# A change to a kernel

A Trainium2 kernel in raw Bass. Each change is traced through the code before it is run; then its result is given, and at the end why.

## The inputs

From the reference program:

~~~python
kernel_name = 'mk_gnn_resnorm_d4_gnn_r32_c984d5'
~~~

The reference program's inputs, by name, type and shape:

~~~text
x: float32 [3125, 32]
src: int32 [100000]
dst: int32 [100000]
edge_type_86: int32 [100000]
L0_gnn_weight: float32 [16, 32, 32]
L0_gnn_w_comp: float32 [86, 16]
L0_gnn_self_loop_weight: float32 [32, 32]
L0_gnn_A1_w: float32 [32, 32]
L0_gnn_A1_b: float32 [32]
L0_gnn_A2_w: float32 [32, 32]
L0_gnn_A2_b: float32 [32]
L0_gnn_rel_emb: float32 [86, 32]
L2_gnn_attn_w: float32 [64]
~~~

## The kernel

This version passes the check below. Parts that the changes do not touch are left out, as marked.

~~~python
from contextlib import ExitStack
from math import sqrt
import concourse.bass as bass
from concourse import mybir
F32, I32 = mybir.dt.float32, mybir.dt.int32
I8, BF16, F16, FP8, U8 = mybir.dt.int8, mybir.dt.bfloat16, mybir.dt.float16, mybir.dt.float8e4, mybir.dt.uint8
ALU, ACT, AX = mybir.AluOpType, mybir.ActivationFunctionType, mybir.AxisListType
P = 128
NODES, FEAT = 3125, 32
BLOCKS = -(-NODES // P)
NODES_PAD = BLOCKS * P
EDGES = 100000
TILES = -(-EDGES // P)
# ... lines 14 to 24 left out
SLOTS = 4
GROUPS = -(-TILES // SLOTS)
WINDOW = SLOTS * P
GROUPED = GROUPS * WINDOW
# ... lines 29 to 34 left out
DUO = 2
DUOS = GROUPS // DUO
WIDE = DUO * SLOTS
LINE = 4
LINES = GROUPS // LINE
LINE_DUOS = LINE // DUO
LINE_BUFS = 3
BATCH = 4
BATCHES = GROUPS // BATCH
BATCH_DUOS = BATCH // DUO
AHEAD = 11
SIDES = 14
PAGES = 5
DELAY = 2
ROW_PAGES = 6
STORE_DELAY = SIDES + 10
LINE_ROWS = 98
LINE_GROUPS = GROUPS // LINE_ROWS
# ... lines 53 to 79 stand in the diff
FIRST_SIDES = FIRST_STORED * P // PAGE - 1
MIXES = BASES + 1
# ... lines 82 to 84 left out
assert QUARTERS * PER_QUARTER == BASES
# ... lines 86 to 88 left out
PROJ = 2 * FEAT + SCORED
PROJ_AT, PROJ_PER_BANK = 100, 5
assert LINES * LINE == GROUPS == BATCHES * BATCH and PAIRS <= BANK and LINE_ROWS * LINE_GROUPS == GROUPS
assert DUOS * DUO == GROUPS and LINE_DUOS * DUO == LINE and BATCH_DUOS * DUO == BATCH == LINE and PICKED[-1] < DUOS
ADJ_COLS = BLOCKS * P
# ... lines 94 to 118 left out
class Chain:
    def __init__(self, eng, sem):
        self.eng, self.sem, self.count, self.loops = eng, sem, 0, []
    def value(self):
        total = self.count
        for var, per_turn, _, _ in self.loops:
            total = var * per_turn + total
        return total
    def link(self, instruction):
        self.step(instruction)
        self.wait()
# ... lines 130 to 136 left out
    def leave(self):
        _, per_turn, turns, start = self.loops.pop()
        assert self.count - start == per_turn, (self.count - start, per_turn)
        self.count = start + turns * per_turn
class Carver:
    def __init__(self, whole, words):
        self.whole, self.words, self.at = whole, words, 0
    def cut(self, cols, dt=F32, n=P, n0=0):
        size = {F32: 4, I32: 4, BF16: 2, F16: 2, FP8: 1, U8: 1}[dt]
        words = -(-cols * size // 4)
        ap = self.whole[n0:n0 + n, self.at:self.at + words]
        self.at += words
        assert self.at <= self.words, (self.at, self.words)
        return (ap if dt == F32 else ap.bitcast(dt))[:, 0:cols]
def gnn(nc, x_pad, edges, src_cols, pick_rows, dst_cols, next_cols, bases, dst_rows_in, rel_rows_in, a1_rows, a2_rows, rel_emb_cols,
         weight, w_comp, w_comp_t, self_loop, a1_t, a2_t, rel_emb, attn_w, out):
    ctx = ExitStack()
    with ctx:
        def sb(name, shape, dt=F32):
            return ctx.enter_context(nc.sbuf_tensor(name, shape, dt))
        def sem(name):
            return ctx.enter_context(nc.semaphore(name))
        feat_table = nc.dram_tensor("feat_table", [NODES_PAD, ROW], F32, kind="Internal").ap()
        dst_table = nc.dram_tensor("dst_table", [NODES_PAD, FEAT], F32, kind="Internal").ap()
# ... lines 161 to 167 stand in the diff
        dst_rows = sb("dst_rows", [P, BLOCKS, FEAT])
        agg = sb("agg", [P, BLOCKS, FEAT + 1])
        work = sb("work", [P, BLOCKS, FEAT])
        stat = sb("stat", [P, 4, BLOCKS])
        src_norm = sb("src_norm", [P, BLOCKS])
        dst_norm = sb("dst_norm", [P, BLOCKS])
        aggT = sb("aggT", [P, NODES_PAD])
        a12 = sb("a12", [FEAT + 1, PROJ])
        a1_n = sb("a1_n", [FEAT, SCORED])
        a2_n = sb("a2_n", [FEAT, SCORED])
        rel_emb_t = sb("rel_emb_t", [FEAT, RELS])
        sl = sb("sl", [FEAT, FEAT])
        attn = sb("attn", [P, 2 * FEAT])
        mix = sb("mix", [P, MIX_COLS, FEAT])
        rel_side = sb("rel_side", [RELS, REL_COLS])
        ident = sb("ident", [P, P])
        ones = sb("ones", [P, P])
        eps = sb("eps", [P, 1])
        spare = sb("spare", [P, 1])
        pair_no = sb("pair_no", [P, HOTS * BLOCKS], F16)
# ... lines 188 to 194 stand in the diff
        ADJ_WORDS = -(-BLOCKS * ADJ_COLS // 4)
        adj_words = sb("adj_words", [P, ADJ_WORDS])
        adj = adj_words[:, :].bitcast(FP8)[:, 0:BLOCKS * ADJ_COLS].rearrange("p (b n) -> p b n", b=BLOCKS)
        adj_bytes = adj_words[:, :].bitcast(U8)[:, 0:BLOCKS * ADJ_COLS].rearrange("p (b n) -> p b n", b=BLOCKS)
        old = Carver(adj_words, ADJ_WORDS)
# ... lines 200 to 202 left out
        lastT = old.cut(NODES_PAD, n=FEAT)
# ... lines 204 to 206 left out
        last_no, last_src = old.cut(BLOCKS, I32), old.cut(BLOCKS, I32)
        zeros = old.cut(BANK)
# ... lines 209 to 230 stand in the diff
        prep.at = stay.at
# ... lines 232 to 237 stand in the diff
        row_of = bad_words.bitcast(I32).rearrange("p (g k) -> p g k", k=SLOTS)
        carried = prep.cut(GROUPS)
        rel_line, dst_line = [prep.cut(LINE_GROUPS * WINDOW, I32, n=LINE_ROWS) for _ in range(2)]
        line_parts = prep.cut(2 * LINE_GROUPS * WINDOW, BF16, n=LINE_ROWS).rearrange("p (j e) -> p j e", j=2)
        q_whole, q_rest = [prep.cut(BLOCKS * SCORED).rearrange("p (b c) -> p b c", b=BLOCKS) for _ in range(2)]
        rel_parts = prep.cut(3 * REL_COLS, BF16, n=RELS).rearrange("p (j c) -> p j c", j=3)
        rel_rest = prep.cut(REL_COLS, n=RELS)
# ... lines 245 to 250 stand in the diff
        lines = sweep.cut(LINE_BUFS * LINE * WINDOW, BF16, n=SIDE).rearrange("p (h e) -> p h e", h=LINE_BUFS)
        score, weight_e = [sweep.cut(2 * WIDE).rearrange("p (h k) -> p h k", h=2) for _ in range(2)]
        dst_hot = sweep.cut(2 * LINE * SLOTS * HOTS, BF16).rearrange("p (h k d) -> p h k d", h=2, d=HOTS)
# ... lines 254 to 258 left out
        picked = sweep.cut(WIDE * PICK_WIDE * FEAT)
# ... lines 260 to 265 left out
        nothing = sweep.cut(DUO * PAGE * MIX_COLS, BF16, n=1)
        square_sums = sweep.cut(GROUPS)
        COUNTS, FETCHED, MIXED, PICK_AT_BANK, SMALL = [bank * BANK for bank in (0, 2, 4, 6, 7)]
        MOVED = MIXED + BANK + BANK - FEAT
        dense = Carver(arena, ARENA)
        dense.at = GROUPS * SLOTS + GROUPS + 1
        parts = dense.cut(2 * BLOCKS * (PARTS + 1), F16).rearrange("p (s b c) -> p s b c", s=2, b=BLOCKS)
        restart = dense.cut(BLOCKS * FEAT).rearrange("p (b f) -> p b f", b=BLOCKS)
        keep, unscale, last_keep = dense.cut(BLOCKS), dense.cut(BLOCKS), dense.cut(BLOCKS)
        s_src, s_dst, least, level, top = [dense.cut(BLOCKS) for _ in range(5)]
# ... lines 276 to 278 left out
        score_row = dense.cut(NODES_PAD)
        scaled = dense.cut(2 * BLOCKS * SOFT).rearrange("p (e b c) -> p e b c", e=2, b=BLOCKS)
        soft_parts = dense.cut(BLOCKS * 4 * SOFT, F16).rearrange("p (b h e c) -> p b h e c", b=BLOCKS, h=2, e=2)
        NODE_WORDS = NODES_PAD // 4
# ... lines 283 to 292 left out
        kept.at = ARENA - NODES // 4 - 1 - (PIECES + 1) * BLOCKS
# ... lines 294 to 302 left out
        ps = ctx.enter_context(nc.psum_tensor("ps", [P, 8 * BANK], F32))
# ... lines 304 to 310 left out
        def proj_blocks(n, first, last):
            banks = ps[:, n * BANK:n * BANK + PROJ_PER_BANK * PROJ_AT].rearrange("p (b c) -> p b c", c=PROJ_AT)
            return banks[:, :, first:last]
# ... lines 314 to 332 left out
        parts_split, first_parts_stored, parts_stored = sem("parts_split"), sem("first_parts_stored"), sem("parts_stored")
        rows_made, rows_stored = sem("rows_made"), sem("rows_stored")
        bad_counted, bad_summed = sem("bad_counted"), sem("bad_summed")
        flag_ready = sem("flag_ready")
        gathered = [sem(f"gathered_{u}") for u in range(AHEAD)]
# ... lines 338 to 345 stand in the diff
        squared, counts_out, counts_copied = sem("squared"), sem("counts_out"), sem("counts_copied")
        score_ready, weight_ready = sem("score_ready"), sem("weight_ready")
# ... lines 348 to 382 left out
        lastT_out, lastT_ready, current_out = sem("lastT_out"), sem("lastT_ready"), sem("current_out")
        root_in, root_out = sem("root_in"), sem("root_out")
# ... lines 385 to 391 stand in the diff
        TABLES = {P_REL: 2, P_SUM: 3, P_MAX: 5, P_SOFT: 6, P_OUTDEG: 6, P_PROP: 7}
# ... lines 393 to 401 left out
        def load_lines(eng, c):
            of, h = slice(c * LINE * WINDOW, (c + 1) * LINE * WINDOW), c % LINE_BUFS
            eng.dma_start(lines[0:RELS, h, :], line_table[0:1, of].to_broadcast([RELS, LINE * WINDOW]))\
               .then_inc(line_in[h], 16)
            eng.dma_start(lines[RELS:SIDE, h, :], line_table[1:2, of].to_broadcast([PAGE, LINE * WINDOW]))\
# ... lines 407 to 409 left out
        def _(sp):
            sp.dma_start(src_t, src_cols).then_inc(src_loaded, 16)
            for to, of in ((dst_t, dst_cols.rearrange("p (g k) -> p g k", k=SLOTS)),
                           (next_t, next_cols.rearrange("p (g k) -> p g k", k=SLOTS)), (base_t, bases),
                           (dst_line, dst_rows_in), (rel_line, rel_rows_in)):
                sp.dma_start(to, of).then_inc(edges_loaded, 16)
            loads = [(a12[:, 0:FEAT], a1_t), (a12[:, FEAT:2 * FEAT], a2_t),
# ... lines 417 to 419 left out
                     (attn[:], attn_w.to_broadcast([P, 2 * FEAT]))]
# ... lines 421 to 425 left out
            assert len(loads) == LOADS
            for dst, src in loads:
                sp.dma_start(dst, src).then_inc(inputs_loaded, 16)
# ... lines 429 to 436 stand in the diff
            sp.wait_ge(parts_split, 1)
            by_block = dst_parts.rearrange("(b p) (j c) -> p b j c", p=P, j=3)
# ... lines 439 to 444 stand in the diff
                    base = sp.value_load(base_t[0:1, g:g + 1], min_val=0, max_val=NODES_PAD - PAGE)
# ... lines 446 to 448 left out
                    sp.dma_start(agg_table[bass.ds(base, PAGE), :], agg_rows[n * PAGE:(n + 1) * PAGE, c % ROW_PAGES, :])\
# ... lines 450 to 460 stand in the diff
                        sp.wait_ge(parts_stored, 16)
                    base = sp.value_load(base_t[0:1, g:g + 1], min_val=0, max_val=NODES_PAD - PAGE)
                    sp.dma_start(side[RELS:SIDE, g % SIDES].rearrange("d j c -> d (j c)"),
                                 dst_parts[bass.ds(base, PAGE), :]).then_inc(side_in[g % SIDES], 16)
# ... lines 465 to 470 left out
                for g in range(GROUPS - STORE_DELAY, GROUPS):
                    store_rows(g)
                sp.wait_ge(rows_paged, 16 * GROUPS)
                sp.dma_start(agg[:, EARLY:BLOCKS - 1, 0:FEAT],
                             agg_table[EARLY * P:(BLOCKS - 1) * P, :].rearrange("(b p) f -> p b f", p=P)).then_inc(agg_loaded, 16)
                last = rows_of(BLOCKS - 1)
                sp.dma_start(agg[0:last, BLOCKS - 1, 0:FEAT], agg_table[(BLOCKS - 1) * P:NODES, :]).then_inc(agg_loaded, 16)
            def run_dense():
                by_block = out.rearrange("(b p) f -> p b f", p=P)
                for nth, (b0, b1) in enumerate(((0, EARLY), (EARLY, BLOCKS))):
# ... lines 481 to 483 left out
            def run_general():
                sp.dma_start(feat_table.rearrange("(b p) c -> p b c", p=P), rows[:]).then_inc(rows_stored, 16)
                for to, of in ((rel_rows[:, 0:FEAT], rel_emb), (wc, w_comp_t), (wb, weight)):
                    sp.dma_start(to, of).then_inc(embedding_in, 16)
# ... lines 488 to 511 left out
        def _(pool):
            def numbers(to, pattern, base, step):
                pool.iota(to, pattern=pattern, base=base, channel_multiplier=step,
                          allow_small_or_imprecise_dtypes=True).then_inc(constants_made, 1)
            numbers(pair_no[:], [[1, HOTS * BLOCKS]], 0, 0)
# ... lines 517 to 523 stand in the diff
                               pattern=[[-1, P]], channel_multiplier=1).then_inc(constants_made, 1)
            def gather(to, table, index, done):
# ... lines 526 to 537 left out
            def run_sweep():
                for d in range(AHEAD, DUOS):
# ... lines 540 to 582 left out
        def _(pe):
            pe.wait_ge(x_loaded, 16)
            pe.wait_ge(constants_made, CONSTANTS)
# ... lines 586 to 605 left out
            def run_sweep():
                pe.wait_ge(sweep_cleared, 1)
                def fetch(d):
# ... lines 609 to 613 left out
                    for k in range(WIDE):
                        g = d * DUO + k // SLOTS
                        if k % SLOTS == 0:
                            pe.wait_ge(side_in[g % SIDES], 16 * (g // SIDES + 1))
# ... lines 618 to 623 left out
                def count(g):
                    k0 = g % DUO * SLOTS
                    if k0 == 0:
                        pe.wait_ge(pairs_ready, g // DUO + 1)
# ... lines 628 to 644 left out
                def clear_mixed(at):
                    n = DUO * PAGE * MIX_COLS
                    nc.tensor.matmul(ps[:, at:at + n], nothing[:, 0:P], nothing[:, 0:n], start=True, stop=False)
                def mix_product(at, r, first, width, rows_of_slot, factors, last):
                    m0, m1 = r * PER_QUARTER, (r + 1) * PER_QUARTER if r < QUARTERS - 1 else MIXES
                    to = ps[r * FEAT:(r + 1) * FEAT, at + first * MIX_COLS:at + (first + width) * MIX_COLS]
                    return nc.tensor.matmul(to.rearrange("p (d m) -> p d m", m=MIX_COLS)[:, :, 0:m1 - m0], rows_of_slot,
                                            factors[:, :, m0:m1], start=False, stop=last, tile_position=(0, r * FEAT))
                def sum_mixed(d):
                    pe.wait_ge(mixed_ready, d + 1)
                    at, h, u = MIXED + d % 2 * BANK, d % 2, d % AHEAD
                    for k in range(WIDE):
                        first = k // SLOTS * PAGE + STARTS[k % SLOTS]
                        width = HOTS if k == SLOTS - 1 else WIDTH
# ... lines 659 to 661 left out
                    if d + 1 < DUOS:
                        if d >= 1:
                            pe.wait_ge(sumsT_copied, d)
                        if d % BATCH_DUOS == 0 and d >= BATCH_DUOS:
                            pe.wait_ge(moved_copied, d // BATCH_DUOS)
# ... lines 667 to 671 left out
                def times_bases(c):
                    pe.wait_ge(sumsT_copied, (c + 1) * BATCH_DUOS)
                    for m in range(MIX_COLS):
# ... lines 675 to 689 stand in the diff
                                                  stop=(j == PICK_DEEP - 1 and t == 1 and k % SLOTS == SLOTS - 1))
                    mm.then_inc(pick_used, 1)
                clear_mixed(MIXED)
                fetch(0)
                for g in range(DUO):
                    count(g)
                for d in range(DUOS):
                    if d + 1 < DUOS:
                        fetch(d + 1)
                        for g in range((d + 1) * DUO, (d + 2) * DUO):
                            count(g)
# ... lines 701 to 707 stand in the diff
                nc.tensor.matmul(ps[:, SMALL:SMALL + 1], ones[:], flag_parts[:, 0:1], start=True, stop=True)\
                  .then_inc(flags_summed, 1)
            def run_dense():
# ... lines 711 to 714 left out
                def first_propagation():
                    last_block = BLOCKS - 1
                    def first_products(j, first, last):
                        for b in range(first, last):
# ... lines 719 to 731 left out
                def neighbour_sum(before, half, cols):
                    parts_before = before - SETS + len(halves)
                    for n in range(SETS):
# ... lines 735 to 738 left out
                        for first, last in spans:
# ... lines 740 to 856 left out
        def _(act):
# ... lines 858 to 865 left out
            for nth, c in enumerate(range(0, NODES_PAD, BANK)):
                w = min(BANK, NODES_PAD - c)
                act.wait_ge(xT_out, nth + 1)
                a.copy(xT[0:FEAT, c:c + w], ps[0:FEAT, c:c + w]).then_inc(xT_ready, 1)
            for n in range(BLOCKS // PROJ_PER_BANK):
                act.wait_ge(projected, n + 1)
                last = a.copy(q_whole[:, n * PROJ_PER_BANK:(n + 1) * PROJ_PER_BANK, :], proj_blocks(n, 2 * FEAT, PROJ))
            last.then_inc(q_made, 1)
            for n in range(BLOCKS // PROJ_PER_BANK):
                own = slice(n * PROJ_PER_BANK, (n + 1) * PROJ_PER_BANK)
# ... lines 876 to 886 stand in the diff
                    act.wait_ge(counts_out, g + 1)
                    at = COUNTS + g % 2 * BANK
                    a.activation(squares, ps[:, at:at + PAIRS], ACT.Square, saturate=False,
                                 accum_out=square_sums[:, g:g + 1])\
                     .then_inc(squared, 1)
                    if g >= PAGES:
                        act.wait_ge(pages_moved, g - PAGES + 1)
                    a.activation(pages[:, g % PAGES], ps[:, at:at + PAIRS].rearrange("p (d b) -> p b d", d=PAGE), ACT.Copy,
                                 saturate=False).then_inc(counts_copied, 1)
                    act.wait_ge(squared, g + 1)
                def copy_sums(d):
                    act.wait_ge(mixed_used, d + 1)
                    c, n = d // BATCH_DUOS, d % BATCH_DUOS
# ... lines 900 to 902 left out
                    a.copy(sumsT[:, c % 2, :, n * DUO * PAGE:(n + 1) * DUO * PAGE],
                           ps[:, at:at + DUO * PAGE * MIX_COLS].rearrange("p (d m) -> p m d", m=MIX_COLS))\
                     .then_inc(sumsT_copied, 1)
                def copy_moved(c):
                    act.wait_ge(moved_out, c + 1)
                    if c >= ROW_PAGES:
                        act.wait_ge(rows_paged, 16 * BATCH * (c - ROW_PAGES + 1))
                    a.copy(agg_rows[:, c % ROW_PAGES, :], ps[0:BATCH * PAGE, MOVED:MOVED + FEAT]).then_inc(moved_copied, 1)
                def move_page(g):
                    base = act.value_load(base_t[0:1, g:g + 1], min_val=0, max_val=NODES_PAD - PAGE)
                    act.wait_ge(counts_copied, g + 1)
                    if g >= 1:
                        act.wait_ge(pages_moved, g)
                    a.activation(adj_bytes[:, :, bass.ds(base, PAGE)], page_bytes[:, g % PAGES], ACT.Copy)\
                     .then_inc(pages_moved, 1)
                PIECES_FROM = [-(-(final_after(PIECE * (e + 1)) + 1) // DUO) for e in range(PIECES)]
                assert all(at + BLOCKS <= until for at, until in zip(PIECES_FROM, PIECES_FROM[1:] + [DUOS]))
                def count_piece(n):
# ... lines 921 to 924 left out
                        act.wait_ge(pieces_out, n)
# ... lines 926 to 933 stand in the diff
                    if d >= 1:
                        copy_sums(d - 1)
                    c = d // LINE_DUOS
# ... lines 937 to 951 stand in the diff
                def root(nth, b0=0, b1=BLOCKS):
                    act.wait_ge(d_root_in, nth)
                    a.activation(stat[:, 2, b0:b1], stat[:, 1, b0:b1], ACT.Sqrt, bias=eps[:], scale=1.0 / FEAT)\
                     .then_inc(d_root_out, 1)
                def out_degrees(first, last):
                    for b in range(first, last):
# ... lines 958 to 970 left out
                def copy_score_row(first, last):
                    for c in range(first, last):
# ... lines 973 to 1030 left out
        def _(dve):
# ... lines 1032 to 1069 left out
            link(v.tensor_tensor(carried, dst_t[:, :, SLOTS - 1], next_base, ALU.is_equal))
            last_off = dst_off[:, :, SLOTS - 1]
            link(v.scalar_tensor_tensor(out=bad[:, :, SLOTS - 1], in0=last_off, scalar=float(WIDTH), in1=carried,
                                        op0=ALU.is_ge, op1=ALU.is_gt))
            for k in range(SLOTS - 1):
                link(v.tensor_scalar(bad[:, :, k], dst_off[:, :, k], float(PAIR_DSTS[k]), None, ALU.is_ge))
            link(v.scalar_tensor_tensor(out=bad, in0=dst_t, scalar=float(NODES), in1=bad, op0=ALU.is_lt, op1=ALU.mult))
            link(v.tensor_reduce(flag_parts[:, 1:2], bad, AX.XY, ALU.max))
            link(v.tensor_scalar(bad, dst_off, 0.0, None, ALU.is_lt))
            link(v.tensor_reduce(flag_parts[:, 2:3], bad, AX.XY, ALU.max))
            link(v.tensor_tensor(bad, dst_t, next_t, ALU.is_gt))
            link(v.tensor_reduce(flag_parts[:, 3:4], bad, AX.XY, ALU.max))
            link(v.tensor_tensor(bad[:, :, 0], dst_t[:, :, SLOTS - 2], next_base, ALU.is_equal))
            link(v.tensor_reduce(flag_parts[:, 4:5], bad[:, 0:GROUPS - 1, 0], AX.X, ALU.max))
            link(v.tensor_tensor(bad[:, :, 0], next_base, own_base, ALU.subtract))
            link(v.tensor_scalar(bad[:, :, 1], bad[:, :, 0], float(PAGE), None, ALU.is_gt))
            link(v.tensor_reduce(flag_parts[:, 5:6], bad[:, 0:GROUPS - 1, 1], AX.X, ALU.max))
            link(v.tensor_scalar(flag_parts[:, 6:7], base_t[:, 0:1], 0.0, None, ALU.is_gt))
            link(v.tensor_scalar(flag_parts[:, 7:8], base_t[:, GROUPS - 1:GROUPS], float(NODES - PAGE), None, ALU.is_lt))
# ... lines 1089 to 1095 left out
            link(v.scalar_tensor_tensor(out=last_off, in0=carried, scalar=0.0, in1=last_off,
                                        op0=ALU.is_equal, op1=ALU.mult))
            link(v.scalar_tensor_tensor(out=last_off, in0=carried, scalar=float(WIDTH), in1=last_off,
                                        op0=ALU.mult, op1=ALU.add))
            by_slot = src_t.rearrange("p (g k) -> p g k", k=SLOTS)
            dve.wait_ge(src_loaded, 16)
# ... lines 1102 to 1111 stand in the diff
            link(v.tensor_scalar(next_no[:], hot_no[:], 1.0, None, ALU.add))
            dve.wait_ge(pick_loaded, 16)
# ... lines 1114 to 1116 left out
            link(v.tensor_tensor(pick_codes, pick_high, pick_line, ALU.add))
            dve.sem_inc(codes_made, 1)
            link(v.tensor_scalar(pick_of, block_of, PICK_WIDE - 1, None, ALU.bitwise_and))
            for first, every, at in PICK_SETS:
                own = pick_of.rearrange("p g k -> p (g k)")
                own = own[:, PICKED[first] * WIDE:].rearrange("p (d k) -> p d k", k=WIDE)[:, ::at]
                for w in range(PICK_WIDE):
                    link(v.tensor_scalar(pick_mask[:, first::every, :, w], own, float(w), 1.0 / PICK_SCALE,
                                         ALU.is_equal, ALU.mult))
            dve.wait_ge(x_loaded, 16)
            link(v.memset(x_parts[:, :, BLOCKS:PICK_DEEP * PICK_WIDE, :], 0.0))
# ... lines 1128 to 1135 left out
            link(v.tensor_copy(side[0:RELS], rel_parts.unsqueeze(1).to_broadcast([RELS, SIDES, 3, REL_COLS])))
# ... lines 1137 to 1150 left out
            def run_sweep():
                chain = Chain(dve, sweep_steps)
# ... lines 1153 to 1158 stand in the diff
                    h = c % LINE_BUFS
                    dve.wait_ge(line_in[h], 32 * (c // LINE_BUFS + 1))
                    own = lines[:, h, :]
                    v.tensor_scalar(own, own, side_no[0:SIDE, 1:2], None, ALU.is_equal).then_inc(lines_ready, 1)
# ... lines 1163 to 1169 stand in the diff
                def make_rows(d):
                    n = [P, WIDE, P // 2, 2]
                    v.tensor_tensor(row_hot[:, d % 2].rearrange("p k (v i) -> p k v i", i=2),
                                    row_no[:].rearrange("p (v i) -> p v i", i=2).unsqueeze(1).to_broadcast(n),
                                    slots_of(row_twice, d).rearrange("p g k i -> p (g k) i").unsqueeze(2).to_broadcast(n),
                                    ALU.is_equal)
                def make_pairs(d, k0, k1):
                    if k0 == 0 and d >= 2:
                        dve.wait_ge(pairs_used, (d - 1) * DUO)
                    for k in range(k0, k1):
                        n = PAIR_DSTS[k % SLOTS] * BLOCKS
                        last = v.tensor_scalar(pair_hot[:, d % 2, k, 0:n], pair_no[:, 0:n],
                                               pair_of[:, d * DUO + k // SLOTS, k % SLOTS:k % SLOTS + 1], None, ALU.is_equal)
                    if k1 == WIDE:
                        last.then_inc(pairs_ready, 1)
# ... lines 1185 to 1197 left out
                def make_last(d):
# ... lines 1199 to 1201 left out
                    v.tensor_tensor(mixed[:, d % 2, :, :, BASES], next_no[:].unsqueeze(1).to_broadcast(n),
                                    slots_of(last_off_1, d).rearrange("p g k -> p (g k)").unsqueeze(2).to_broadcast(n),
                                    ALU.is_equal)
                def weigh(d):
                    at = d % LINE_DUOS * WIDE
                    dve.wait_ge(weight_ready, d + 1)
                    step(v.scalar_tensor_tensor(out=weighted,
                                                in0=weight_e[:, d % 2, :].unsqueeze(2).to_broadcast([P, WIDE, HOTS]), scalar=0.0,
                                                in1=dst_hot[:, d // LINE_DUOS % 2, at:at + WIDE, :], op0=ALU.max, op1=ALU.mult))
                def make_mixed(d):
                    chain.wait()
                    n = [P, WIDE, HOTS, BASES]
# ... lines 1214 to 1229 stand in the diff
                    dve.wait_ge(pick_used, PICK_DEEP * (c + 1))
                    n = [P, WIDE * PICK_WIDE, FEAT]
                    step(v.tensor_tensor(picked.rearrange("p (w f) -> p w f", f=FEAT),
                                         ps[:, PICK_AT_BANK:PICK_AT_BANK + WIDE * PICK_WIDE * FEAT]
                                         .rearrange("p (w f) -> p w f", f=FEAT),
                                         pick_mask[:, c].rearrange("p k w -> p (k w)").unsqueeze(2).to_broadcast(n), ALU.mult))
                def add_halves():
                    half = PICK_WIDE // 2
                    chain.wait()
                    dve.sem_inc(pick_read, 1)
                    step(v.tensor_tensor(picked_of[:, :, 0:half], picked_of[:, :, 0:half], picked_of[:, :, half:PICK_WIDE], ALU.add))
# ... lines 1241 to 1244 left out
                make_dst_hot(0)
                make_rows(0)
# ... lines 1247 to 1253 stand in the diff
                        make_pairs(d + 1, 0, 3)
                    scores_of(d)
# ... lines 1256 to 1264 left out
                        make_pairs(d + 1, 6, WIDE)
                    if picked_now is not None:
# ... lines 1267 to 1278 stand in the diff
                dve.wait_ge(pages_moved, GROUPS)
                link(v.tensor_reduce(flag_parts[:, 1:2], square_sums, AX.X, ALU.max))
# ... lines 1281 to 1285 left out
            def run_dense():
# ... lines 1287 to 1293 left out
                def over(per_node, b0, b1, cols=FEAT):
                    return per_node[:, b0:b1].unsqueeze(2).to_broadcast([P, b1 - b0, cols])
                def centered(b0, b1):
                    own = x[:, b0:b1, :]
                    link(v.tensor_reduce(stat[:, 0, b0:b1], own, AX.X, ALU.add))
                    link(v.scalar_tensor_tensor(out=own, in0=over(stat[:, 0, :], b0, b1), scalar=-1.0 / FEAT, in1=own,
                                                op0=ALU.mult, op1=ALU.add))
                    link(v.tensor_tensor(work[:, b0:b1, :], own, own, ALU.mult))
# ... lines 1302 to 1321 left out
                def first_norm(nth, b0, b1):
                    own = x[:, b0:b1, :]
# ... lines 1324 to 1433 left out
                def soft_start(half):
                    b0, b1 = halves[half]
                    own, new = total[:, b0:b1, :], work[:, b0:b1, :]
# ... lines 1437 to 1690 left out
    after = np.full((GROUPED,), NOWHERE, np.int32)
# ... lines 1692 to 1720 left out
~~~

## The check

Each version is built for the chip and then run in the instruction-level simulator with its race detector on. The run must end, and the outputs must be finite and agree with the reference within bounds. A version can fail by a data race, a semaphore race, a deadlock, NaN or inf, wrong values, a read of memory that it has not written, or a refusal by the build. The simulator fills memory that was never written with NaN and refuses most reads of bytes that still belong to an earlier tile.

## Change 1, to the kernel above

~~~diff
--- before.py
+++ after.py
@@ -53,27 +53,28 @@
 NOWHERE = NODES_PAD - 1
 PICK_WIDE = 4
 PICK_DEEP = -(-BLOCKS // PICK_WIDE)
-PICK_RING = 4
 PICK_SCALE = 128.0
 PICK_LIMIT = 500.0
-PICK_UNITS = ((2, 2, 2, 1), (3, 2, 2))
+PICK_UNITS = ((3, 2, 2),)
 def pick_plan():
     starts, units, picked, at = [], {}, [], 1
-    while at + len(PICK_UNITS[len(picked) % 2]) + 1 < DUOS:
+    while at + len(PICK_UNITS[len(picked) % len(PICK_UNITS)]) + 1 < DUOS:
         c, deep = len(picked), 0
-        for d, n in enumerate(PICK_UNITS[c % 2]):
+        for d, n in enumerate(PICK_UNITS[c % len(PICK_UNITS)]):
             units[at + d] = [(c, j) for j in range(deep, deep + n)]
             deep += n
         assert deep == PICK_DEEP
         starts.append(at)
-        at += len(PICK_UNITS[c % 2])
+        at += len(PICK_UNITS[c % len(PICK_UNITS)])
         picked.append(at + 1)
     return starts, units, picked
 PICK_STARTS, UNITS_AT, PICKED = pick_plan()
 PICKS = len(PICKED)
 PICK_READ_AT = {d - 1: c for c, d in enumerate(PICKED)}
-CODES_AT = {c if c < 2 else DUO * PICK_STARTS[c - 1] + SIDES: c for c in range(PICKS)}
-assert len(CODES_AT) == PICKS
+PICK_BATCHES = [units for _, units in sorted(UNITS_AT.items())]
+PICK_PLACES = len(PICK_UNITS[0])
+CODES_AT = {n if n < PICK_PLACES else DUO * (d - PICK_PLACES) + SIDES: n for n, d in enumerate(sorted(UNITS_AT))}
+assert len(CODES_AT) == len(PICK_BATCHES) and max(CODES_AT) < GROUPS and len(set(PICK_UNITS)) == 1
 PICK_TURN = sum(len(units) for units in PICK_UNITS)
 PICK_SETS = [(n, len(PICK_UNITS), PICK_TURN) for n in range(len(PICK_UNITS))]
 FIRST_STORED = 5
@@ -161,7 +162,7 @@
         dst_parts = nc.dram_tensor("dst_parts", [NODES_PAD, 3 * REL_COLS], BF16, kind="Internal").ap()
         agg_table = nc.dram_tensor("agg_table", [NODES_PAD, FEAT], F32, kind="Internal").ap()
         line_table = nc.dram_tensor("line_table", [2, GROUPED], BF16, kind="Internal").ap()
-        pick_table = nc.dram_tensor("pick_table", [PICKS, DUO * WINDOW], F16, kind="Internal").ap()
+        pick_table = nc.dram_tensor("pick_table", [PICKS, PICK_DEEP, DUO * WINDOW], F16, kind="Internal").ap()
         rel_table = nc.dram_tensor("rel_table", [RELS, REL_ROW], F32, kind="Internal").ap()
         x = sb("x", [P, BLOCKS, FEAT])
         rows = sb("rows", [P, BLOCKS, ROW])
@@ -188,7 +189,7 @@
         row_no = sb("row_no", [P, P], BF16)
         hot_no = sb("hot_no", [P, HOTS], BF16)
         next_no = sb("next_no", [P, HOTS], BF16)
-        pick_no = sb("pick_no", [P, PICK_DEEP])
+        pick_no, pick_from = sb("pick_no", [P, 1]), sb("pick_from", [P, PICK_DEEP])
         side_no = sb("side_no", [P, 2])
         flags = sb("flags", [1, 2], I32)
         flag_parts = sb("flag_parts", [P, 10])
@@ -209,22 +210,24 @@
         edge, src_row, dst_row = old.cut(EDGE_COLS, I32), old.cut(ROW), old.cut(FEAT)
         score_g, edge_no, val = old.cut(4), old.cut(1), old.cut(FEAT + 1)
         start_g = old.cut(BLOCKS * FEAT).rearrange("p (b f) -> p b f", b=BLOCKS)
-        ARENA = 23880
+        ARENA = 23872
         arena = sb("arena", [P, ARENA])
         stay = Carver(arena, ARENA)
         src_t = stay.cut(GROUPS * SLOTS, I32)
         base_t = stay.cut(GROUPS + 1, I32)
-        pair_of, dst_off, last_off_1 = [stay.cut(GROUPS * SLOTS).rearrange("p (g k) -> p g k", k=SLOTS) for _ in range(3)]
+        pair_of = stay.cut(GROUPS * SLOTS).rearrange("p (g k) -> p g k", k=SLOTS)
+        own_off, last_off_1 = [stay.cut(GROUPS * SLOTS, BF16).rearrange("p (g k) -> p g k", k=SLOTS) for _ in range(2)]
         row_twice = stay.cut(2 * GROUPS * SLOTS, BF16).rearrange("p (g k i) -> p g k i", k=SLOTS, i=2)
         xp = stay.cut(AHEAD * WIDE * SCORED).rearrange("p (u k c) -> p u k c", u=AHEAD, k=WIDE)
         side = stay.cut(SIDES * 3 * REL_COLS, BF16, n=SIDE).rearrange("p (u j c) -> p u j c", u=SIDES, j=3)
-        codes = stay.cut(2 * DUO * WINDOW, F16).rearrange("p (h e) -> p h e", h=2)
+        first_hot = stay.cut(PICK_UNITS[0][0] * DUO * WINDOW, F16)
         pick_mask = stay.cut(PICKS * WIDE * PICK_WIDE, F16).rearrange("p (c k w) -> p c k w", c=PICKS, k=WIDE)
         pick = Carver(aggT, NODES_PAD)
         pick.at = NODES_PAD - 2 * PICK_DEEP * PICK_WIDE * FEAT // 2
         x_parts = pick.cut(2 * PICK_DEEP * PICK_WIDE * FEAT, F16).rearrange("p (t b f) -> p t b f", t=2, f=FEAT)
         pick.at = 0
-        pick_hot = pick.cut(PICK_RING * DUO * WINDOW, F16).rearrange("p (j e) -> p j e", j=PICK_RING)
+        pick_hot = [first_hot] + [pick.cut(n * DUO * WINDOW, F16) for n in PICK_UNITS[0][1:]]
+        assert pick.at <= NODES_PAD - 2 * PICK_DEEP * PICK_WIDE * FEAT // 2
         q_parts = aggT[:, 0:BLOCKS * 3 * REL_COLS // 2 + 1].bitcast(BF16)[:, 0:BLOCKS * 3 * REL_COLS]\
             .rearrange("p (b j c) -> p b j c", b=BLOCKS, j=3)
         prep = Carver(arena, ARENA)
@@ -232,6 +235,7 @@
         xT = prep.cut(NODES_PAD, n=FEAT + 1)
         dst_words, next_words = prep.cut(GROUPS * SLOTS), prep.cut(GROUPS * SLOTS)
         dst_t, next_t = [of.bitcast(I32).rearrange("p (g k) -> p g k", k=SLOTS) for of in (dst_words, next_words)]
+        dst_off, not_last = [prep.cut(GROUPS * SLOTS).rearrange("p (g k) -> p g k", k=SLOTS) for _ in range(2)]
         block_of = prep.cut(GROUPS * SLOTS, I32).rearrange("p (g k) -> p g k", k=SLOTS)
         bad_words = prep.cut(GROUPS * SLOTS)
         bad = bad_words.rearrange("p (g k) -> p g k", k=SLOTS)
@@ -245,6 +249,7 @@
         norm_parts = prep.cut(2 * FEAT + 4, n=1)
         pick_line, pick_high = rel_line[0:PICKS, :], dst_line[0:PICKS, :]
         pick_codes = line_parts[0:PICKS, 0, :].bitcast(F16)
+        shifted = Carver(adj_words, ADJ_WORDS).cut(PICK_DEEP * DUO * WINDOW, F16, n=PICKS).rearrange("p (j e) -> p j e", j=PICK_DEEP)
         pick_of = row_of
         sweep = Carver(arena, ARENA)
         sweep.at = stay.at
@@ -338,8 +343,9 @@
         line_in = [sem(f"line_in_{h}") for h in range(LINE_BUFS)]
         side_in = [sem(f"side_in_{u}") for u in range(SIDES)]
         side_made = sem("side_made")
-        pick_loaded, codes_made, codes_stored = sem("pick_loaded"), sem("codes_made"), sem("codes_stored")
-        code_in = [sem(f"code_in_{h}") for h in range(2)]
+        pick_loaded, codes_made, codes_shifted, codes_stored = [sem(of) for of in
+                                                                ("pick_loaded", "codes_made", "codes_shifted", "codes_stored")]
+        code_in = [sem(f"code_in_{h}") for h in range(PICK_PLACES)]
         pick_hots, pick_used, pick_read = sem("pick_hots"), sem("pick_used"), sem("pick_read")
         lines_ready, fetched = sem("lines_ready"), sem("fetched")
         pairs_ready, pairs_used = sem("pairs_ready"), sem("pairs_used")
@@ -385,7 +391,7 @@
         result_ready, stored = sem("result_ready"), sem("stored")
         LOADS = 13
         EDGE_LOADS = 5
-        CONSTANTS = 7
+        CONSTANTS = 8
         serial = {p: p * TILES for p in range(6)}
         summed = [p for p in range(6) if p != P_MAX]
         nth_sum = {p: n + 1 for n, p in enumerate(summed)}
@@ -429,8 +435,6 @@
             sp.wait_ge(lines_made, 1)
             sp.dma_start(line_table.rearrange("j (p e) -> p j e", p=LINE_ROWS), line_parts).then_inc(lines_stored, 16)
             sp.dma_start(pick_line, pick_rows).then_inc(pick_loaded, 16)
-            sp.wait_ge(codes_made, 1)
-            sp.dma_start(pick_table, pick_codes).then_inc(codes_stored, 16)
             sp.wait_ge(lines_stored, 16)
             sp.wait_ge(projected, BLOCKS // PROJ_PER_BANK)
             load_lines(sp, 0)
@@ -439,6 +443,8 @@
             sp.dma_start(by_block[:, 0:FIRST_STORED], q_parts[:, 0:FIRST_STORED]).then_inc(first_parts_stored, 16)
             def run_sweep():
                 sp.wait_ge(first_parts_stored, 16)
+                sp.wait_ge(codes_shifted, 1)
+                sp.dma_start(pick_table, shifted).then_inc(codes_stored, 16)
                 sp.wait_ge(codes_stored, 16)
                 def store_rows(g):
                     c, n = g // BATCH, g % BATCH
@@ -450,11 +456,14 @@
                       .then_inc(rows_paged, 16)
                 for g in range(GROUPS):
                     if g in CODES_AT:
-                        c = CODES_AT[g]
-                        if c >= 2:
-                            sp.wait_ge(pick_hots, (c - 1) * PICK_DEEP)
-                        sp.dma_start(codes[:, c % 2, :], pick_table[c:c + 1, :].to_broadcast([P, DUO * WINDOW]))\
-                          .then_inc(code_in[c % 2], 16)
+                        n = CODES_AT[g]
+                        (c, j), deep, place = PICK_BATCHES[n][0], len(PICK_BATCHES[n]), n % PICK_PLACES
+                        if n == 1:
+                            sp.wait_ge(parts_stored, 16)
+                        if n >= PICK_PLACES:
+                            sp.wait_ge(pick_used, j + deep + PICK_DEEP * (c - 1))
+                        sp.dma_start(pick_hot[place], pick_table[c:c + 1, j:j + deep, :].rearrange("c j e -> c (j e)")
+                                     .to_broadcast([P, deep * DUO * WINDOW])).then_inc(code_in[place], 16)
                     if g >= SIDES:
                         sp.wait_ge(fetched, (g - SIDES) // DUO + 1)
                     if g == FIRST_SIDES:
@@ -517,7 +526,8 @@
             numbers(row_no[:], [[1, P]], 0, 0)
             numbers(hot_no[:], [[1, HOTS]], 0, 0)
             numbers(side_no[:, 0:1], [[1, 1]], 0, 1)
-            numbers(pick_no[:], [[P, PICK_DEEP]], 0, 1)
+            numbers(pick_no[:], [[1, 1]], 0, 1)
+            numbers(pick_from[:], [[-P, PICK_DEEP]], 0, 0)
             pool.memset(ident[:], 0.0).then_inc(constants_made, 1)
             pool.wait_ge(constants_made, CONSTANTS - 1)
             pool.affine_select(out=ident[:], in_=ident[:], compare_op=ALU.not_equal, fill=1.0, base=0,
@@ -675,15 +685,16 @@
                         mm = nc.tensor.matmul(ps[0:BATCH * PAGE, MOVED:MOVED + FEAT], sumsT[:, c % 2, m, :], mix[:, m, :],
                                               start=(m == 0), stop=(m == MIX_COLS - 1))
                     mm.then_inc(moved_out, 1)
-                def pick_unit(c, j):
-                    u = c * PICK_DEEP + j
-                    pe.wait_ge(pick_hots, u + 1)
+                def pick_unit(n, c, j):
+                    at_unit = (j - PICK_BATCHES[n][0][1]) * DUO * WINDOW
+                    pe.wait_ge(pick_hots, n + 1)
                     if j == 0:
                         pe.wait_ge(pick_read, c)
                     for k in range(WIDE):
                         at = PICK_AT_BANK + k * PICK_WIDE * FEAT
                         for t in range(2):
-                            mm = nc.tensor.matmul(ps[:, at:at + PICK_WIDE * FEAT], pick_hot[:, u % PICK_RING, k * P:(k + 1) * P],
+                            mm = nc.tensor.matmul(ps[:, at:at + PICK_WIDE * FEAT],
+                                                  pick_hot[n % PICK_PLACES][:, at_unit + k * P:at_unit + (k + 1) * P],
                                                   x_parts[:, t, j * PICK_WIDE:(j + 1) * PICK_WIDE, :]
                                                   .rearrange("p b f -> p (b f)"),
                                                   start=(j == 0 and t == 0 and k % SLOTS == 0),
@@ -701,7 +712,7 @@
                     if d % BATCH_DUOS == 0 and d >= BATCH_DUOS:
                         times_bases(d // BATCH_DUOS - 1)
                     for c, j in UNITS_AT.get(d, []):
-                        pick_unit(c, j)
+                        pick_unit(d - PICK_STARTS[0], c, j)
                     sum_mixed(d)
                 times_bases(BATCHES - 1)
                 pe.wait_ge(flags_counted, 1)
@@ -876,11 +887,16 @@
                 a.copy(rows[:, own, FEAT:ROW], proj_blocks(n, 0, FEAT))
                 last = a.copy(dst_rows[:, own, :], proj_blocks(n, FEAT, 2 * FEAT))
             last.then_inc(rows_made, 1)
+            act.wait_ge(codes_made, 1)
+            for j in range(PICK_DEEP):
+                last = a.activation(shifted[:, j, :], pick_codes, ACT.Identity, bias=pick_from[0:PICKS, j:j + 1])
+            last.then_inc(codes_shifted, 1)
             act.wait_ge(parts_split, 1)
             act.dma_start(dst_parts.rearrange("(b p) (j c) -> p b j c", p=P, j=3)[:, FIRST_STORED:BLOCKS],
                           q_parts[:, FIRST_STORED:BLOCKS]).then_inc(parts_stored, 16)
             def run_sweep():
                 act.wait_ge(sweep_cleared, 1)
+                act.wait_ge(codes_stored, 16)
                 act.wait_ge(lines_stored, 16)
                 load_lines(act, 1)
                 def copy_counts(g):
@@ -926,8 +942,7 @@
                     a.activation(counted[:, 0:PIECE], adj[:, b, e * PIECE:(e + 1) * PIECE], ACT.Copy, saturate=False,
                                  accum_out=src_counts[:, e, b:b + 1]).then_inc(pieces_out, 1)
                 load_lines(act, 2)
-                for g in range(DUO):
-                    copy_counts(g)
+                copy_counts(0)
                 for d in range(DUOS):
                     act.wait_ge(score_ready, d + 1)
                     a.activation(weight_e[:, d % 2, :], score[:, d % 2, :], ACT.Tanh, scale=1.0 / sqrt(FEAT))                     .then_inc(weight_ready, 1)
@@ -937,15 +952,17 @@
                     if d % LINE_DUOS == 0 and c >= 1 and c + 2 < LINES:
                         act.wait_ge(fetched, d)
                         load_lines(act, c + 2)
-                    if d % BATCH_DUOS == 0 and d >= BATCH_DUOS:
-                        copy_moved(d // BATCH_DUOS - 1)
-                    for g in range(d * DUO, (d + 1) * DUO):
-                        if g + DELAY < GROUPS:
-                            copy_counts(g + DELAY)
-                        move_page(g)
+                    for g in range(d * DUO + 1, (d + 1) * DUO + 1):
+                        if g < GROUPS:
+                            copy_counts(g)
+                        if g >= DELAY:
+                            move_page(g - DELAY)
+                        if g % DUO and d % BATCH_DUOS == 0 and d >= BATCH_DUOS:
+                            copy_moved(d // BATCH_DUOS - 1)
                     for e, at in enumerate(PIECES_FROM):
                         if 0 <= d - at < BLOCKS:
                             count_piece(e * BLOCKS + d - at)
+                move_page(GROUPS - 1)
                 copy_sums(DUOS - 1)
                 copy_moved(BATCHES - 1)
             def run_dense():
@@ -1102,10 +1119,11 @@
             link(v.tensor_scalar(block_of, by_slot, 7, None, ALU.logical_shift_right))
             link(v.tensor_scalar(row_of, by_slot, P - 1, None, ALU.bitwise_and))
             link(v.tensor_copy(row_twice, row_of.unsqueeze(3).to_broadcast([P, GROUPS, SLOTS, 2])))
-            link(v.tensor_tensor(last_off_1, dst_t, next_t, ALU.not_equal))
+            link(v.tensor_tensor(not_last, dst_t, next_t, ALU.not_equal))
+            link(v.tensor_copy(own_off, dst_off))
             link(v.scalar_tensor_tensor(out=pair_of, in0=dst_off, scalar=float(BLOCKS), in1=block_of,
                                         op0=ALU.mult, op1=ALU.add))
-            link(v.scalar_tensor_tensor(out=last_off_1, in0=dst_off, scalar=1.0, in1=last_off_1, op0=ALU.add, op1=ALU.mult))
+            link(v.scalar_tensor_tensor(out=last_off_1, in0=dst_off, scalar=1.0, in1=not_last, op0=ALU.add, op1=ALU.mult))
             dve.wait_ge(constants_made, CONSTANTS)
             link(v.tensor_scalar(side_no[:, 1:2], side_no[:, 0:1], float(RELS), float(RELS), ALU.is_ge, ALU.mult))
             link(v.tensor_tensor(side_no[:, 1:2], side_no[:, 0:1], side_no[:, 1:2], ALU.subtract))
@@ -1153,6 +1171,7 @@
                 link, step = chain.link, chain.step
                 link(v.memset(nothing, 0.0))
                 link(v.memset(square_sums, 0.0))
+                dve.wait_ge(codes_stored, 16)
                 link(v.memset(adj_bytes[:, :, NODES - PAGE:ADJ_COLS], 0))
                 dve.sem_inc(sweep_cleared, 1)
                 def make_lines(c):
@@ -1163,7 +1182,7 @@
                 def make_dst_hot(c):
                     n = [P, LINE * SLOTS, HOTS]
                     link(v.tensor_tensor(dst_hot[:, c % 2], hot_no[:].unsqueeze(1).to_broadcast(n),
-                                         dst_off[:, c * LINE:(c + 1) * LINE, :].rearrange("p g k -> p (g k)").unsqueeze(2)
+                                         own_off[:, c * LINE:(c + 1) * LINE, :].rearrange("p g k -> p (g k)").unsqueeze(2)
                                          .to_broadcast(n), ALU.is_equal))
                 def slots_of(per_slot, d):
                     return per_slot[:, d * DUO:(d + 1) * DUO]
@@ -1214,16 +1233,9 @@
                     v.tensor_tensor(mixed[:, d % 2, :, :, 0:BASES],
                                     fetched_of(d)[:, :, SCORED:REL_COLS].unsqueeze(2).to_broadcast(n),
                                     weighted.unsqueeze(3).to_broadcast(n), ALU.mult).then_inc(mixed_ready, 1)
-                def make_pick_hot(c, j):
-                    u = c * PICK_DEEP + j
-                    if j == 0:
-                        if c == 0:
-                            dve.wait_ge(first_parts_stored, 16)
-                            dve.wait_ge(parts_stored, 16)
-                        dve.wait_ge(code_in[c % 2], 16 * (c // 2 + 1))
-                    if u >= PICK_RING:
-                        dve.wait_ge(pick_used, u - PICK_RING + 1)
-                    v.tensor_scalar(pick_hot[:, u % PICK_RING, :], codes[:, c % 2, :], pick_no[:, j:j + 1], None, ALU.is_equal)\
+                def make_pick_hots(n):
+                    dve.wait_ge(code_in[n % PICK_PLACES], 16 * (n // PICK_PLACES + 1))
+                    v.tensor_scalar(pick_hot[n % PICK_PLACES], pick_hot[n % PICK_PLACES], pick_no[:], None, ALU.is_equal)\
                      .then_inc(pick_hots, 1)
                 picked_of = picked.rearrange("p (k w f) -> p k w f", k=WIDE, w=PICK_WIDE)
                 def mask_picked(c):
@@ -1247,7 +1259,7 @@
                 make_pairs(0, 0, WIDE)
                 make_lines(1)
                 for d in range(DUOS):
-                    c, own = d // LINE_DUOS, UNITS_AT.get(d, [])
+                    c = d // LINE_DUOS
                     picked_now, more = PICK_READ_AT.get(d), d + 1 < DUOS
                     products_of(d)
                     if more:
@@ -1267,12 +1279,10 @@
                         add_pairs(picked_now)
                     if d % LINE_DUOS == 1 and c + 1 < LINES:
                         make_dst_hot(c + 1)
-                    for n in own[0:1]:
-                        make_pick_hot(*n)
                     make_last(d)
                     weigh(d)
-                    for n in own[1:]:
-                        make_pick_hot(*n)
+                    if d in UNITS_AT:
+                        make_pick_hots(d - PICK_STARTS[0])
                     make_mixed(d)
                     if d % LINE_DUOS == 0 and c >= 1 and c + 1 < LINES:
                         make_lines(c + 1)
~~~

### Trace

1. The hunks, in the diff's order.
- Constants: `PICK_UNITS` becomes `((3, 2, 2),)`. `PICK_RING` goes. `PICK_BATCHES`, `PICK_PLACES` and a new `CODES_AT` appear.
- `pick_table` gains a `PICK_DEEP` dimension. `pick_no` becomes [P, 1] and `pick_from` [P, 7] is new.
- Arena: `ARENA` 23872, `own_off` and `last_off_1` in BF16, `first_hot` replaces `codes`, `pick_hot` is a list of three, `dst_off` moves to `prep` and `not_last` is new there.
- `shifted` lies over `adj_words`.
- Semaphores: `codes_shifted`, a third `code_in`; `CONSTANTS` is 8.
- SP: the table store moves into `run_sweep`, and code loads go straight into `pick_hot`.
- Pool: one more iota. PE: `pick_unit(n, c, j)`.
- ACT: the shifts, a wait on `codes_stored`, and a new order of copies, page moves and `copy_moved`.
- DVE: `not_last`, `own_off`, a wait before the `adj` memset, `make_pick_hots(n)` in place.

2. Plan by hand. BLOCKS=25, PICK_DEEP=7, GROUPS=196, DUOS=98. `at` runs 1, 4, ..., 91 (91+4=95<98; 94+4=98 stops). So PICKS=31, `PICKED` is 5, 8, ..., 95, and `UNITS_AT` has d=1..93, n=d-1. `CODES_AT` has keys 0, 1, 2, then 2(d-3)+14: 16, 18, ..., 194. All differ and stay below 196. `PICK_SETS` is (0, 1, 3): 784-40=744 columns are 93 duos, and `::3` gives 31, matching `pick_mask[:, 0::1]`.

3. Do the values still select the right rows? The old compare was code == 128j+p. Now `pick_from` is -128j on every partition, ACT's Identity with that bias gives code-128j, and DVE compares with p. Codes reach 895 and shifts fall to -768, both exact in F16. The ACT shift has a [31, 1] bias beside [31, 1024] data, a legal pointer operand. Batches hold j=0-2, 3-4, 5-6, and `at_unit` counts from the first j of the batch, so the slices match the sizes 3, 2, 2.

4. Who makes `pick_from` before ACT reads it? Pool increments `constants_made`: five older writes before affine_select become six iotas plus the memset, 7 in all, which meets `CONSTANTS - 1`; affine_select makes 8. DVE waits for 8 before its `codes_made` increment, and ACT waits on that. Closed through DVE.

5. `shifted` covers 3584 words of `adj_words`, partitions 0-30. Its readers and overwriters: SP stores it after `codes_shifted`; the DVE memset of `adj_bytes` follows `wait_ge(codes_stored, 16)`; ACT's `move_page` follows the same wait. The other carvings shown there belong to the general path by their names; those code lines are left out, so nothing is claimed about them.

6. Does ACT's read of `pick_codes` meet sweep writes to the arena? `pick_codes` starts 3200+1568+1568+784+784+196+2048=10148 words past `stay.at` and spans 512. SP's early `lines` load takes words 0-1023, over `xT`, after `projected`. DVE's memsets of `nothing` and `square_sums` precede its new wait; both are cut late in `sweep`, after `lines`, `picked` and several left-out buffers. Their exact offsets cannot be formed from the printed lines, so this stays a small doubt. Everything DVE writes afterwards, and everything after `sweep_cleared`, follows the store.

7. Space. Stay changes by -784 (two BF16 buffers at 392 each), +512 (`first_hot` 1536 against 1024) and +64 (`pick_mask` 496 against 432): -208 words. Prep gains 1568-208=1360 words. The full sum needs `SCORED` and left-out cuts; with PROJ at most 100, SCORED is at most 36, and the printed cuts leave over 1000 words of room. `pick_from` adds 28 bytes, while `ARENA` gives back 32. In `aggT`, places 1 and 2 use 2048 words against a limit of 3200-896=2304.

8. Are `q_parts` still being stored when places 1 and 2 fill? SP waits for `first_parts_stored` at the start of the sweep and for `parts_stored` at n=1. Place 0 is `first_hot`, outside `aggT`. The removed DVE waits are replaced.

9. Ring. `code_in[n % 3]` has one load in flight: n=3 waits for `pick_used` 0+3+0=3, the end of batch 0. n=4 waits 3+2+0=5; n=92 (c=30, j=5) waits 5+2+203=210, the end of batch 89. PE increments `pick_used` per unit, DVE's compare precedes PE's reads through `pick_hots` n+1, and the DVE wait is 16(n//3+1). The in-place compare has identical source and destination patterns.

10. Can SP stall everyone there? At g=2d+8 it waits for PE's duo d-3. That duo needs `side` only to group 2d-3, already loaded. Row stores at that point need about duo d-6. No circle.

11. ACT order, the riskiest timing. Before the loop comes copy 0. At duo d it copies 2d+1 and 2d+2 and moves 2d-1 and 2d. First trip: copy 1, copy 2, move 0. Middle, d=50: copy 101, move 99, `copy_moved(24)`, copy 102, move 100. Last, d=97: copy 195, move 193, move 194, then move 195 after the loop. Page reuse: copy g needs g-4 moves, and moves through g-3 are issued already.

12. Does PE block on the later copy? In duo d it runs count(2d+2) and count(2d+3), the latter needing bank (2d+1)%2 free, so copy 2d+1. ACT reaches that after score_ready d+1 and copy_sums(d-1). The scores need fetch(d), from the prior PE duo, and pairs_used 2d, also earlier; copy_sums needs sum_mixed(d-1). `copy_moved` waits for times_bases, which PE issues after count(2d+3); copy 2d+1 stands before `copy_moved`, so the possible cycle does not form. Bank 5 is cleared after `moved_copied` d//2, as printed.

13. `count_piece` starts at d=ceil((f+1)/2). By then move 2d is issued, and it waited for pages_moved 2d, at least f+1. So the page of group f has landed before the read, which matters since the Trainium skill warns that an engine's queue order alone does not make a read-after-write safe.

14. Is the prep table wait a circle? ACT needs `codes_made`; DVE gets there through SP's `pick_loaded` and Pool, and nothing printed makes it need ACT's shift. In the sweep: ACT's shift, SP's store, DVE, `sweep_cleared`, then ACT. Straight.

15. BF16 offsets: integers up to 256 are exact, rounding larger ones cannot produce a value near HOTS, and `own_off` is copied after `last_off` gets its final value. `dst_off` has no remaining printed reader in the sweep.

16. Weighing: no certain fault emerged. The riskiest new access is `shifted` over `adj_words`, closed by both waits on `codes_stored`; the reordered ACT copies close by the position of `copy_moved`. Left-out lines and the arena sum leave some doubt. The forecast is that the version passes.

Verdict before the run: it passes the check (chance of passing: 84 in 100).

### Result

The version passed the check. It also gave the right result on a Trainium2 chip.

## Why change 1 passed

A near version deadlocked:

~~~text
DeadlockException: Deadlock detected!
simulate(): machine quiescent with 44 timeline(s) still parked — deadlock:
  core 0 I-20678: parked on SemWait { wait: SyncWait { sync_type: semaphore, id: 159, ant_name: Some("pick_hots"), wait_mode: sem_ge_imm, wait_value: Some(92), wait_reg: None }, receive_overhead_ns: 29 }
  core 0 I-206
~~~

From that version to this one:

~~~diff
--- before.py
+++ after.py
@@ -74,6 +74,6 @@
 PICK_BATCHES = [units for _, units in sorted(UNITS_AT.items())]
 PICK_PLACES = len(PICK_UNITS[0])
-CODES_AT = {n if n < PICK_PLACES else DUO * (d - 1) + SIDES: n for n, d in enumerate(sorted(UNITS_AT))}
-assert len(CODES_AT) == len(PICK_BATCHES) and len(set(PICK_UNITS)) == 1
+CODES_AT = {n if n < PICK_PLACES else DUO * (d - PICK_PLACES) + SIDES: n for n, d in enumerate(sorted(UNITS_AT))}
+assert len(CODES_AT) == len(PICK_BATCHES) and max(CODES_AT) < GROUPS and len(set(PICK_UNITS)) == 1
 PICK_TURN = sum(len(units) for units in PICK_UNITS)
 PICK_SETS = [(n, len(PICK_UNITS), PICK_TURN) for n in range(len(PICK_UNITS))]
~~~

The easiest place to break is the schedule of SP's code loads. SP issues a batch only at `if g in CODES_AT` inside `for g in range(GROUPS)`, so a key of 196 or more loses its load silently. Recounted: batches n = 0 to 92 stand at d = n + 1. With `DUO * (d - PICK_PLACES) + SIDES`, the last two keys are 192 and 194, both below 196, and `max(CODES_AT) < GROUPS` states that bound.

The near version used `DUO * (d - 1) + SIDES`. There n = 90 falls at 194, while n = 91 and n = 92 fall at 196 and 198. Its check `len(CODES_AT) == len(PICK_BATCHES)` still held.

For n = 91 DVE waits for `code_in[1]` at 16 * 31 = 496, but only 30 loads use that place, giving 480. `make_pick_hots(91)` therefore never increments, and PE stays at `wait_ge(pick_hots, n + 1)` with value 92, exactly the wait in the message. DVE's part is read from the code, since the message is cut off.

The earlier keys do not close a circle. At g = 2d + 8 SP waits for the units of duo d - 3, and PE's side rows up to group 2d - 3 are already issued. The deciding rule, that each awaited increment needs an issued load, comes from the code.

The trace in hindsight. Step 2 decided it by finding the last key, 194, below 196; steps 9 and 10 added the ring counts and the absence of a circle. Step 4 is false at "five older writes before affine_select": there were six, five iotas and the memset; the new total of 7 stands. Step 7's "over 1000 words of room" was a guess, because `REL_COLS` and several cuts are not printed; the build settles that space. Step 6 left the offsets of `nothing` and `square_sums` open, and step 13 rested on the left-out `final_after`; the race-checked pass settles both for the simulator, and the chip gave the right result.

To carry over. When loads are issued from a dictionary keyed by loop index, compute the largest key against the loop's range and count the loads per semaphore against its last wait; a check on the number of keys does not show that each is visited.
